# A change to a kernel

A Trainium2 kernel in raw Bass. Each change is traced through the code before it is run; then its result is given, and at the end why.

## The inputs

From the reference program:

~~~python
kernel_name = 'mk_decoder_postln_d2_seqx_r4_27cb67'
~~~

The reference program's inputs, by name, type and shape:

~~~text
x: float32 [2, 1024, 256]
ctx_1024: float32 [2, 77, 256]
mask_BxS2_ik0: int32 [2, 77]
mask_Bx1x1xS2_ff1: float32 [2, 1, 1, 77]
L0_attn_W_in: float32 [256, 256]
L0_attn_W_router: float32 [4, 256]
L0_attn_W_kv: float32 [256, 256]
L0_attn_W_beta: float32 [128, 256]
L0_attn_b_beta: float32 [4, 32]
L0_attn_W_q: float32 [32, 256]
L0_attn_W_out: float32 [256, 32]
L0_xattn_Wq: float32 [256, 256]
L0_xattn_bq: float32 [256]
L0_xattn_Wk: float32 [256, 256]
L0_xattn_bk: float32 [256]
L0_xattn_Wv: float32 [256, 256]
L0_xattn_bv: float32 [256]
L0_xattn_Wo: float32 [256, 256]
L0_xattn_bo: float32 [256]
L0_ffn_proj: float32 [256, 16]
L0_ffn_C1: float32 [16, 128]
L0_ffn_Win1: float32 [257, 128]
L0_ffn_Wout1: float32 [1024, 128]
L0_ffn_C2: float32 [16, 128]
L0_ffn_Win2: float32 [1025, 128]
L0_ffn_Wout2: float32 [256, 128]
L1_attn_W_qkv: float32 [256, 3072]
L1_attn_W_out: float32 [1024, 256]
L1_xattn_wq: float32 [256, 256]
L1_xattn_bq: float32 [256]
L1_xattn_wk: float32 [256, 256]
L1_xattn_bk: float32 [256]
L1_xattn_wv: float32 [256, 256]
L1_xattn_bv: float32 [256]
L1_xattn_wo: float32 [256, 256]
L1_xattn_bo: float32 [256]
L1_ffn_w_gate: float32 [704, 256]
L1_ffn_w_up: float32 [704, 256]
L1_ffn_w_down: float32 [256, 704]
~~~

## The kernel

This version passes the check below. Parts that the changes do not touch are left out, as marked.

~~~python
import concourse.bass as bass
from concourse import mybir
from contextlib import ExitStack
F32 = mybir.dt.float32
BF16 = mybir.dt.bfloat16
I32 = mybir.dt.int32
ALU = mybir.AluOpType
ACT = mybir.ActivationFunctionType
AX = mybir.AxisListType
P = 128
B, T, D = 2, 1024, 256
KT = D // P
NB, NS = 4, 32
GT = 256
NG = T // GT
GN = B * GT
TILES = GN // P
# ... lines 18 to 58 left out
class Room:
# ... lines 60 to 62 left out
    def sb(self, name, shape, dt=F32):
        return self.ctx.enter_context(self.nc.sbuf_tensor(f"{self.stage}_{name}", shape, dt))
    def ps(self, name, shape):
        return self.ctx.enter_context(self.nc.psum_tensor(f"{self.stage}_{name}", shape, F32))
    def sem(self, name):
        self.sems.append(self.ctx.enter_context(self.nc.semaphore(f"{self.stage}_{name}")))
# ... lines 69 to 75 left out
def constants(nc, ident, ones, blockmask, headmask, shift, corner, qmask):
    with ExitStack() as ctx:
# ... lines 78 to 82 left out
        def _(pool):
# ... lines 84 to 111 left out
class StepsIn:
# ... lines 113 to 127 left out
    def wait_stored(self, eng):
        for stored in self.stored:
            eng.wait_ge(stored, self.STORED * NG // 2)
# ... lines 131 to 137 left out
def project(nc, ident, shift, corner, qmask, xT, w_inT, w_krT, w_q4T, w_vT, w_betaT, b_beta, k_rows, coef_rows, gate_rows,
            w_last, qbd, steps_in):
    NKR = P + NB
    with ExitStack() as ctx:
# ... lines 142 to 173 left out
        def _(sp):
# ... lines 175 to 195 left out
            for g in range(NG):
                if g < NG - 2:
# ... lines 198 to 205 left out
        def _(pe):
# ... lines 207 to 216 left out
            for g in range(NG):
# ... lines 218 to 234 left out
                if g < NG - 1:
# ... lines 236 to 249 left out
        def _(act):
# ... lines 251 to 257 left out
            for g in range(NG):
# ... lines 259 to 267 left out
                if g < NG - 1:
# ... lines 269 to 275 left out
        def _(dve):
# ... lines 277 to 288 left out
            for g in range(NG):
# ... lines 290 to 360 left out
def alone(steps):
    for _ in steps:
        pass
class Chain:
    TILES = GT // P
# ... lines 366 to 373 left out
CTILES = Chain.TILES
# ... lines 375 to 384 left out
class Norm:
    LINKS = 3
    def __init__(self, ch, name, src, x, y, y_ready, half, free=None):
        self.ch, self.src, self.x, self.y, self.y_ready, self.free, self.half = ch, src, x, y, y_ready, free, half
        self.stats = ch.sb(name + "_stats", [P, CTILES, 6])
        self.mv, self.rstd, self.var = ch.sb(name + "_mv", [P, CTILES, 2]), ch.sb(name + "_rstd", [P, CTILES]), ch.sb(name + "_var", [P, CTILES])
        self.var_ready, self.rstd_ready, self.ready, self.links = (
            ch.sem(name + "_var_ready"), ch.sem(name + "_rstd_ready"), ch.sem(name + "_ready"), ch.sem(name + "_links"))
    def dve(self, dve, g):
        link = ChainLinks(dve, self.links, self.LINKS, g)
        if self.free and g > 0:
            dve.wait_ge(self.free, g * 16)
        dve.wait_ge(self.y_ready, g + 1)
        for j in range(CTILES):
            ins = dve.tensor_tensor(self.x[:, j, :], self.src[:, j, :], self.y(j), ALU.add)
        yield from link(ins)
        for j in range(CTILES):
            ins = dve.bn_stats(self.stats[:, j, :], self.x[:, j, :])
        yield from link(ins)
        for j in range(CTILES):
            ins = dve.bn_aggr(self.mv[:, j, :], self.stats[:, j, :])
        yield from link(ins)
        dve.tensor_scalar(self.var[:, :], self.mv[:, :, 1], LN_EPS, None, ALU.add).then_inc(self.var_ready, 1)
        yield
        dve.wait_ge(self.rstd_ready, g + 1)
        for j in range(CTILES):
            ins = dve.tensor_scalar(self.x[:, j, :], self.x[:, j, :], self.mv[:, j, 0:1], self.rstd[:, j:j + 1],
                                    ALU.subtract, ALU.mult)
        ins.then_inc(self.ready, 1)
        link.close()
    def pool(self, pool, g):
        pool.wait_ge(self.var_ready, g + 1)
        pool.tensor_tensor(self.rstd[:, :], self.var[:, :], self.half[:, 0:CTILES], ALU.pow).then_inc(self.rstd_ready, 1)
class Flip:
# ... lines 419 to 421 left out
    def pe(self, pe, g):
        pe.wait_ge(self.x_ready, g + 1)
        for k in range(KT):
            for j in range(CTILES):
                mm = pe.transpose(self.ch.banks[2][:, k * GT + j * P:k * GT + (j + 1) * P], self.x[:, j, k * P:(k + 1) * P], self.ident[:, :])
        mm.then_inc(self.flipped, 1)
    def act(self, act, g):
        act.wait_ge(self.flipped, g + 1)
        act.activation(self.xT[:, :, :], self.ch.banks[2][:, :].rearrange("p (k t) -> p k t", k=KT), ACT.Copy).then_inc(self.ready, 1)
class ContextWeights:
    LOADS = 16 * 11
    def __init__(self, room, name, keep_masked, ident, ones, blockmask, headmask):
        self.keep_masked = keep_masked
        self.ident, self.ones, self.blockmask, self.headmask = ident, ones, blockmask, headmask
        sb = lambda n, s, dt=F32: room.sb(f"{name}_{n}", s, dt)
# ... lines 437 to 517 left out
class CrossAttention:
    BANK_HEADS = ((0, 6), (6, 12), (12, 16))
    def __init__(self, ch, w):
# ... lines 521 to 523 left out
        self.top, self.wide_top, self.topT = sb("top", [P, CTILES, H]), sb("wide_top", [P, CTILES, P]), sb("topT", [P, GT])
# ... lines 525 to 529 left out
    def queries_pe(self, pe, g, xT, x_flipped):
        w, banks = self.w, self.ch.banks
        pe.wait_ge(x_flipped, g + 1)
        for f in range(KT):
            for k in range(KT):
                mm = pe.matmul(banks[3][:, f * GT:(f + 1) * GT], w.w[:, 0, k, f * P:(f + 1) * P], xT[:, k, :], start=(k == 0), stop=(k == KT - 1))
        mm.then_inc(self.q_made, 1)
    def queries_act(self, act, g):
        w, banks = self.w, self.ch.banks
        act.wait_ge(self.q_made, g + 1)
        for to in (self.qb, self.q):
            for f in range(KT):
                ins = act.activation(to[:, f, :], banks[3][:, f * GT:(f + 1) * GT], ACT.Identity, bias=w.bqk[:, 0, f:f + 1])
        ins.then_inc(self.q_ready, 1)
    def rough_pe(self, pe, g, j, norm3=None):
        w, b, banks = self.w, self.ch.b, self.ch.banks
        if j == 0:
            pe.wait_ge(self.q_ready, g + 1)
            if g > 0:
                pe.wait_ge(norm3.links, (g - 1) * norm3.LINKS + 1)
        else:
            pe.wait_ge(self.r_taken, g * (CTILES - 1) + j)
        for bank, (h0, h1) in zip(banks, self.BANK_HEADS):
            n = h1 - h0
            pe.matmul(bank[:, 0:n * S2], w.onesb[0:3, 0:P], bcast(w.bias3[0:3, b, :], 1, n), start=True, stop=False)
            for f in range(KT):
                lo, hi = max(h0, f * HF), min(h1, (f + 1) * HF)
                if lo < hi:
                    mm = pe.matmul(bank[:, (lo - h0) * S2:(hi - h0) * S2], self.qb[:, f, j * P:(j + 1) * P],
                                   w.rough_keys[:, f, b, lo - f * HF:hi - f * HF, :].rearrange("p h s -> p (h s)"), start=False, stop=(hi == h1))
        mm.then_inc(self.r_ready, 1)
    LINKS = 1 + 1
    def top_dve(self, dve, g, j, link):
        banks = self.ch.banks
        dve.wait_ge(self.r_ready, g * CTILES + (j + 1))
        for bank, (h0, h1) in zip(banks, self.BANK_HEADS):
            ins = dve.tensor_reduce(self.top[:, j, h0:h1], bank[:, 0:(h1 - h0) * S2].rearrange("p (h s) -> p h s", h=h1 - h0), AX.X, ALU.max)
        if j < CTILES - 1:
            ins.then_inc(self.r_taken, 1)
            return
        alone(link(ins))
        for j in range(CTILES):
            ins = dve.tensor_copy(self.wide_top[:, j, :].rearrange("p (c r) -> p c r", c=QUADS)[:, :, 0:2 * KT].rearrange("p c (f e) -> p f c e", f=KT),
                                  self.top[:, j, :].rearrange("p (f c e) -> p f c e", f=KT, c=QUADS))
        ins.then_inc(self.top_ready, 1)
    def turn_tops_pe(self, pe, g):
        pe.wait_ge(self.top_ready, g + 1)
        for j in range(CTILES):
# ... lines 578 to 615 left out
    def values_dve(self, dve, g, link):
# ... lines 617 to 619 left out
        alone(link(dve.reciprocal(rden, banks[1][:, :])))
        dve.tensor_tensor(self.aT[:, :, :].rearrange("p f t -> p (f t)"), banks[0][:, :], rden, ALU.mult).then_inc(self.a_ready, 1)
        link.close()
    def output_pe(self, pe, g):
        w = self.w
        pe.matmul(self.ch.banks[3][:, :], w.ones[0:1, 0:P], bcast(w.bvo[:, 1, :], 1, CTILES), start=True, stop=False)
        pe.wait_ge(self.a_ready, g + 1)
        for j in range(CTILES):
            for f in range(KT):
                mm = pe.matmul(self.ch.y(j), self.aT[:, f, j * P:(j + 1) * P], w.w[:, 3, f, :], start=False, stop=(j == CTILES - 1 and f == KT - 1))
        mm.then_inc(self.y_ready, 1)
class EntmaxWeights:
    OT = O1 // P
    LOADS = 16 * 9
    def __init__(self, room, name):
        sb, sem = (lambda n, s: room.sb(f"{name}_{n}", s)), (lambda n: room.sem(f"{name}_{n}"))
# ... lines 636 to 660 left out
class Beside:
    def __init__(self, *parts):
        self.parts, self.at = list(parts), None
    def until(self, step):
        while self.parts:
            base, part = self.parts[0]
            if self.at is None:
                self.at = base + next(part)
            if self.at > step:
                return
            slot = next(part, None)
# ... lines 672 to 689 left out
    def dve(self, dve, i, link, at):
        yield at
        dve.wait_ge(self.y_ready, i + 1)
        dve.bn_stats(self.stats[:, 0, :], self.y[0])
        yield at + 0.5
        ins = dve.bn_stats(self.stats[:, 1, :], self.y[1])
        yield from link(ins, at + 1)
        dve.bn_aggr(self.mv[:, 0, :], self.stats[:, 0, :])
        yield at + 1.5
        ins = dve.bn_aggr(self.mv[:, 1, :], self.stats[:, 1, :])
        yield from link(ins, at + 2)
        dve.tensor_scalar(self.var[:, :], self.mv[:, :, 1], LN_EPS, None, ALU.add).then_inc(self.var_ready, 1)
        yield at + 4
        dve.wait_ge(self.rstd_ready, i + 1)
        dve.scalar_tensor_tensor(self.low[:, :], self.mv[:, :, 0], -1.0, self.rstd[:, :], ALU.mult, ALU.mult).then_inc(self.low_ready, 1)
# ... lines 705 to 707 left out
    def act(self, act, i, at):
        yield at
        act.wait_ge(self.low_ready, i + 1)
        act.activation(self.x[:, 0, :], self.y[0], ACT.Identity, bias=self.low[:, 0:1], scale=self.rstd[:, 0:1])
        yield at + 1
        act.activation(self.x[:, 1, :], self.y[1], ACT.Identity, bias=self.low[:, 1:2], scale=self.rstd[:, 1:2]).then_inc(self.ready, 1)
class StepLayer:
# ... lines 715 to 717 left out
    def __init__(self, room, banks, acc, context, experts, ident, half, root, wout, xT_now, xT_last, read_summed, steps_in):
# ... lines 719 to 729 left out
        self.top, self.wide_top, self.topT = sb("top", [P, B, H]), sb("wide_top", [P, B, P]), sb("topT", [P, 2 * P])
# ... lines 731 to 749 left out
        self.z0_ready, self.h_made, self.h_ready, self.z2_made, self.z1_ready, self.y3_ready = (
            sem("z0_ready"), sem("h_made"), sem("h_ready"), sem("z2_made"), sem("z1_ready"), sem("y3_ready"))
# ... lines 752 to 758 left out
        self.norm3 = StepNorm(room, "st_norm3", self.x, [k[2][:, 0:D], k[3][:, 0:D]], self.y3_ready, half)
# ... lines 760 to 796 left out
    def pe(self, pe, i):
        w, ff, banks, y = self.w, self.f, self.banks, self.norm1.y
# ... lines 799 to 888 left out
        for n in range(4):
            yield self.H + 4 + n
            pe.wait_ge(self.h_ready, 4 * i + n + 1)
# ... lines 892 to 895 left out
        for j in range(B):
            pe.matmul(self.norm3.y[j], self.ident[:, :], self.x[:, j, :], start=True, stop=False)
        yield self.Z1 + 1
        pe.wait_ge(self.z1_ready, i + 1)
        for j in range(B):
            mm = pe.matmul(self.norm3.y[j], self.zT[:, 1, j * P:(j + 1) * P], ff.o2[:, :], start=False, stop=True)
        mm.then_inc(self.y3_ready, 1)
        yield from self.turn(pe, i, self.norm3, banks[4], self.TURN3)
    def act(self, act, i):
        w, ff, banks = self.w, self.f, self.banks
# ... lines 906 to 949 left out
        for n in range(4):
            yield self.H + 1 + n
            act.wait_ge(self.h_made, 4 * i + n + 1)
            act.activation(self.hT[:, 2 * n:2 * n + 2, :].rearrange("p o t -> p (o t)"), self.h_banks[n][:, :], ACT.Gelu).then_inc(self.h_ready, 1)
        yield from self.norm3.act(act, i, self.READ3 + 5)
# ... lines 955 to 959 left out
    def pool(self, pool, i):
# ... lines 961 to 966 left out
        self.norm3.pool(pool, i)
    def dve(self, dve, i, link):
        ff, banks = self.f, self.banks
# ... lines 970 to 979 left out
        for j in range(B):
            for n, (bank, (h0, h1)) in enumerate(zip(self.rough_banks[j], CrossAttention.BANK_HEADS)):
# ... lines 982 to 984 left out
                ins = dve.tensor_reduce(self.top[:, j, h0:h1], bank[:, 0:(h1 - h0) * S2].rearrange("p (h s) -> p h s", h=h1 - h0), AX.X, ALU.max)
# ... lines 986 to 988 left out
            ins = dve.tensor_copy(self.wide_top[:, j, :].rearrange("p (c r) -> p c r", c=QUADS)[:, :, 0:2 * KT].rearrange("p c (f e) -> p f c e", f=KT),
                                  self.top[:, j, :].rearrange("p (f c e) -> p f c e", f=KT, c=QUADS))
# ... lines 991 to 1080 left out
        yield from self.norm3.dve(dve, i, link, self.READ3)
class EarlyRows:
# ... lines 1083 to 1088 left out
    def __init__(self, room, banks, xT_now, turned, w_qkv, kq_rows, v_rows):
# ... lines 1090 to 1094 left out
        self.places = [place for _, places in self.WINDOWS for place in places]
    def load(self, sp, m):
        sp.dma_start(self.w[:, m % 2, :, :], self.w_qkv[m % PAIRS, :, :].rearrange("(k p) c -> p k c", p=P)).then_inc(self.w_loaded[m % 2], 16)
    def sp(self, sp, i):
        for k, (_, _, place) in enumerate(self.places):
# ... lines 1100 to 1108 left out
    def pe(self, pe, i):
        k = 0
        for end, places in self.WINDOWS:
            for bank, place, _ in places:
                to = self.banks[bank]
                n, (h, c) = i * self.N + k, divmod(k, 3)
                m = i * PAIRS + h
                w = self.w[:, m % 2, :, :]
                yield place
                if k == 0:
                    pe.wait_ge(self.turned, i + 1)
                if c == 0:
                    pe.wait_ge(self.w_loaded[m % 2], 16 * (m // 2 + 1))
                if n > 1:
                    pe.wait_ge(self.taken, n - 1)
                if c < 2:
                    for f in range(KT):
                        mm = pe.matmul(to[:, 0:B * ROUND], w[:, f, c * P:(c + 1) * P], self.xT[:, f, :, :].rearrange("p b t -> p (b t)"),
                                       start=(f == 0), stop=(f == KT - 1))
                else:
                    for b in range(B):
                        for f in range(KT):
                            mm = pe.matmul(to[:, b * P:(b + 1) * P], self.xT[:, f, b, :], w[:, f, 2 * P:3 * P], start=(f == 0), stop=(f == KT - 1))
                mm.then_inc(self.made, 1)
                k += 1
            yield end
            pe.wait_ge(self.taken, i * self.N + k)
    def act(self, act, i):
        for k, (bank, _, place) in enumerate(self.places):
            n = i * self.N + k
            yield place
            act.wait_ge(self.made, n + 1)
            if n >= self.SLOTS:
                act.wait_ge(self.stored[n % self.SLOTS], 16 * (n // self.SLOTS))
            act.activation(self.row[:, n % self.SLOTS, :], self.banks[bank][:, 0:B * ROUND], ACT.Copy).then_inc(self.taken, 1)
class Later:
    GAPS = ((0.5, 5), (3.5, 1), (6.5, 1), (8, 1), (27, 8), (48, 11), (59, 14), (73.5, 6), (90.5, 8), (98.5, 2), (108.5, 6))
    def __init__(self, room, ident, ones, blockmask, headmask):
        self.context = ContextWeights(room, "xa", True, ident, ones, blockmask, headmask)
# ... lines 1148 to 1154 left out
    def dve_steps(self, dve, spare):
# ... lines 1156 to 1159 left out
        for ins, last in fp4.setup_dve_steps(dve, work):
            if last:
# ... lines 1162 to 1171 left out
    def dve(self, dve, spare):
        steps = self.dve_steps(dve, spare)
        for slot, n in self.GAPS:
            yield slot
            for _ in range(n):
                next(steps, None)
        for _ in steps:
            pass
def mix_layer(nc, ident, ones, blockmask, headmask, steps_in, gate_rows, qbd, w_last, x_in, w_outT, xattn_w, ctxT, mask, ffn_w,
# ... lines 1181 to 1184 left out
    with ExitStack() as ctx:
# ... lines 1186 to 1206 left out
        context = ContextWeights(room, "xa", False, ident, ones, blockmask, headmask)
# ... lines 1208 to 1223 left out
        def _(sp):
# ... lines 1225 to 1228 left out
            def store(i):
                sp.wait_ge(layer.norm3.ready, i + 1)
# ... lines 1231 to 1265 left out
        def _(dve):
# ... lines 1267 to 1321 left out
        def _(act):
# ... lines 1323 to 1365 left out
        def _(pool):
# ... lines 1367 to 1369 left out
        def _(pe):
# ... lines 1371 to 1433 left out
def self_attention(nc, ident, ones, xT, w, w_qkv, kq_rows, v_rows, aT_rows):
# ... lines 1435 to 1445 left out
    with ExitStack() as ctx:
# ... lines 1447 to 1466 left out
        class Fills:
            def __init__(self, n, first, last):
                self.names = [f for f in FILLS if not (first and f == "DEN0") and not (last and f in AHEAD)]
# ... lines 1470 to 1491 left out
        def _(sp):
# ... lines 1493 to 1504 left out
            def moves(h, n, b, first, last):
                fills = Fills(n, first, last)
                if not last:
# ... lines 1508 to 1533 left out
        def _(pe):
# ... lines 1535 to 1593 left out
            def pair(n, b, first, last):
                fills, other = Fills(n, first, last), 1 - b
                for hf in range(2):
                    hp = n * 2 + hf
                    behind = not (first and hf == 0)
                    more = not (last and hf == 1)
                    of, to = (b, 1) if hf == 0 else (other, 0)
                    def rough_next(r):
                        if more:
                            rough_scores(hp + 1, of, to, r)
                    if hf == 1 and not last:
# ... lines 1605 to 1613 left out
                    if hf == 0 and not last:
# ... lines 1615 to 1633 left out
                    if hf == 0 and not last:
# ... lines 1635 to 1639 left out
                    if more:
# ... lines 1641 to 1651 left out
        def _(act):
# ... lines 1653 to 1682 left out
            def pair(n, b, first, last):
                fills, other = Fills(n, first, last), 1 - b
                for hf in range(2):
                    hp = n * 2 + hf
                    fresh = first and hf == 0
                    rows = hf == 0 and not last
# ... lines 1689 to 1712 left out
        def _(pool):
# ... lines 1714 to 1725 left out
            def pair(n, b, first, last):
# ... lines 1727 to 1741 left out
        def _(dve):
# ... lines 1743 to 1745 left out
            def top(hp, r, of=rough):
                t, kh = divmod(r, 2)
                dve.wait_ge(rough_ready, hp * NROUGH + (r + 1))
                dve.tensor_reduce(tops[:, kh, t, :], of[:, :, :], AX.X, ALU.max).then_inc(rough_taken, 1)
# ... lines 1750 to 1763 left out
            for r in range(NROUGH):
                top(0, r, first_rough[r % 2])
            join_tops(0)
            lay_shift(ahead, "TOP0")
            def pair(n, b, first, last):
                fills = Fills(n, first, last)
                for hf in range(2):
                    hp = n * 2 + hf
                    behind = not (first and hf == 0)
                    more = not (last and hf == 1)
# ... lines 1774 to 1776 left out
                    if more:
                        for r in range(4):
                            top(hp + 1, r)
                        for i in range(4):
                            piece(i)
                            top(hp + 1, 4 + i)
# ... lines 1783 to 1849 left out
class QuantiseRoom:
# ... lines 1851 to 1853 left out
    def small(sb, name, n):
        return [sb(name + "_" + s, [P, n // BLK]) for s in ("amax", "scale", "inv")]
# ... lines 1856 to 1876 left out
class Fp4FFN:
# ... lines 1878 to 1880 left out
    PARTS = 2 * CTILES
    def __init__(self, ch, w):
        self.ch, self.w = ch, w
        sb, sem = (lambda n, s: ch.sb("ff_" + n, s)), (lambda n: ch.sem("ff_" + n))
        self.xq, self.xqT = sb("xq", [P, CTILES, D]), sb("xqT", [P, KT, GT])
        self.gate, self.h, self.hq, self.hqT = sb("gate", [P, FI]), sb("h", [P, FI]), sb("hq", [P, FI]), sb("hqT", [P, CTILES, self.FT, P])
        self.work = QuantiseRoom(sb("n", [P, FI]), sb("e", [P, FI]), *QuantiseRoom.small(ch.sb, "q", FI))
        self.xq_ready, self.x_flipped, self.xT_ready, self.gu_ready, self.gate_ready, self.h_ready = (
            sem("xq_ready"), sem("x_flipped"), sem("xT_ready"), sem("gu_ready"), sem("gate_ready"), sem("h_ready"))
        self.hq_ready, self.h_flipped, self.hT_ready, self.y_ready, self.x_links, self.h_links = (
            sem("hq_ready"), sem("h_flipped"), sem("hT_ready"), sem("y_ready"), sem("x_links"), sem("h_links"))
    def round_dve(self, dve, g, x, x_ready):
        link = ChainLinks(dve, self.x_links, Fp4Weights.QLINKS, g)
        dve.wait_ge(x_ready, g + 1)
        for ins, last in quantise(dve, self.work, self.xq[:, :, :], x[:, :, :]):
            if last:
# ... lines 1897 to 1900 left out
    def turn_x_pe(self, pe, g):
        pe.wait_ge(self.xq_ready, g + 1)
        for k in range(KT):
            for j in range(CTILES):
# ... lines 1905 to 1909 left out
    def gate_up_pe(self, pe, g, j):
# ... lines 1911 to 1913 left out
        else:
            pe.wait_ge(self.h_ready, g * CTILES + j)
# ... lines 1916 to 1921 left out
    def gate_act(self, act, g, j):
        banks = self.ch.banks
        act.wait_ge(self.gu_ready, g * CTILES + (j + 1))
        act.activation(self.gate[:, 0:self.SPLIT], banks[0][:, :], ACT.Silu)
        act.activation(self.gate[:, self.SPLIT:FI], banks[1][:, 0:self.REST], ACT.Silu).then_inc(self.gate_ready, 1)
    def hidden_dve(self, dve, g, j):
        link = ChainLinks(dve, self.h_links, Fp4Weights.QLINKS, g * CTILES + j)
        banks = self.ch.banks
        dve.wait_ge(self.gate_ready, g * CTILES + (j + 1))
        up = self.SPLIT - self.REST
        dve.tensor_tensor(self.h[:, 0:up], self.gate[:, 0:up], banks[1][:, self.REST:self.SPLIT], ALU.mult)
        dve.tensor_tensor(self.h[:, up:FI], self.gate[:, up:FI], banks[2][:, 0:FI - up], ALU.mult).then_inc(self.h_ready, 1)
        yield
        dve.wait_ge(self.h_ready, g * CTILES + (j + 1))
        for ins, last in quantise(dve, self.work, self.hq[:, :], self.h[:, :],
                                  (self.h_flipped, g * self.PARTS + 2 * j) if j > 0 else None):
            if last:
                ins.then_inc(self.hq_ready, 1)
            else:
                yield from link(ins)
        link.close()
    def turn_hidden_pe(self, pe, g, j, part, bank):
        if part == 0:
            pe.wait_ge(self.hq_ready, g * CTILES + (j + 1))
        if bank == 3 and j + part > 0:
            pe.wait_ge(self.hT_ready, g * self.PARTS + 2 * j + part)
        for r in range(3):
            c0 = (3 * part + r) * P
            size = min(P, FI - c0)
            mm = pe.transpose(self.ch.banks[bank][0:size, r * P:(r + 1) * P], self.hq[:, c0:c0 + size], self.w.ident[:, :])
        mm.then_inc(self.h_flipped, 1)
    def turn_hidden_act(self, act, g, j, part, bank):
        act.wait_ge(self.h_flipped, g * self.PARTS + (2 * j + part + 1))
        from_, whole = self.ch.banks[bank], 3 - part
        ins = act.activation(self.hqT[:, j, 3 * part:3 * part + whole, :].rearrange("p r t -> p (r t)"), from_[:, 0:whole * P], ACT.Copy)
        if part == 1:
            ins = act.activation(self.hqT[0:FI % P, j, 5, :], from_[0:FI % P, 2 * P:3 * P], ACT.Copy)
        ins.then_inc(self.hT_ready, 1)
    def down_pe(self, pe, g, j):
        if j == 0:
            pe.wait_ge(self.gate_ready, g * CTILES + CTILES)
        pe.wait_ge(self.hT_ready, g * self.PARTS + 2 * j + 2)
        for r in range(self.FT):
            size = min(P, FI - r * P)
            mm = pe.matmul(self.ch.y(j, 0), self.hqT[0:size, j, r, :], self.w.wdT[0:size, r, :], start=(r == 0), stop=(r == self.FT - 1))
        if j == CTILES - 1:
            mm.then_inc(self.y_ready, 1)
def second_layer(nc, ident, later, x_rows, aT_rows, w_o, out):
    CT = AH * AD // P
    with ExitStack() as ctx:
        room = Room(nc, ctx, "two")
        banks = [room.ps(f"bank{i}", [P, 512]) for i in range(8)]
        half, wo, w_loaded = room.sb("half", [P, CTILES]), room.sb("wo", [P, CT, D]), room.sem("w_loaded")
        context, fp4 = later.context, later.fp4
        fp4.turned_room(room, "ff", banks[4:8], ident)
        class Sublayers:
            def __init__(self, b):
                self.ch = ch = Chain(room, b, banks[4 * b:4 * b + 4])
                self.x1, self.x, self.xT = ch.sb("x1", [P, CTILES, D]), ch.sb("x", [P, CTILES, D]), ch.sb("xT", [P, KT, GT])
                self.aT, self.y1 = ch.sb("aT", [P, CT, GT]), ch.sb("y1", [P, CTILES, D])
# ... lines 1982 to 1984 left out
                self.flip1 = Flip(ch, "flip1", self.x1, self.norm1.ready, self.xT, ident)
                self.xa = CrossAttention(ch, context)
                self.norm2 = Norm(ch, "norm2", self.x1, self.x, lambda j: ch.y(j), self.xa.y_ready, half, self.stored)
                self.ff = Fp4FFN(ch, fp4)
                self.norm3 = Norm(ch, "norm3", self.x, self.x, lambda j: ch.y(j, 0), self.ff.y_ready, half)
            def attended_pe(self, pe, g, j):
# ... lines 1991 to 1994 left out
                if j == CTILES - 1:
                    mm.then_inc(self.y1_made, 1)
            def attended_act(self, act, g):
                act.wait_ge(self.y1_made, g + 1)
                act.activation(self.y1[:, :, :].rearrange("p j c -> p (j c)"), self.ch.banks[1][:, :], ACT.Copy).then_inc(self.y1_ready, 1)
            def queries_pe(self, pe, g):
                self.xa.queries_pe(pe, g, self.xT, self.flip1.ready)
            def norm1_dve(self, dve, g):
                dve.wait_ge(self.in_loaded, 16 * g + 16)
                yield from self.norm1.dve(dve, g)
            def links(self, dve, g):
                return ChainLinks(dve, self.xa.links, self.xa.LINKS, g)
            def round_dve(self, dve, g):
                yield from self.norm2.dve(dve, g)
                yield
                yield from self.ff.round_dve(dve, g, self.x, self.norm2.ready)
        one, two = chains = [Sublayers(b) for b in range(B)]
        block = ctx.enter_context(nc.Block())
        @block.sync
        def _(sp):
            def load_a(g, c):
                sp.dma_start(c.aT[:, :, :], aT_rows[:, c.ch.b, bass.ts(g, GT)].rearrange("(c p) t -> p c t", p=P)).then_inc(c.a_loaded, 16)
            def load_x(g, c):
                sp.dma_start(c.x1[:, :, :], x_rows[c.ch.b, bass.ts(g, GT), :].rearrange("(j p) c -> p j c", p=P)).then_inc(c.in_loaded, 16)
            sp.dma_start(wo[:, :, :], w_o.rearrange("(k p) c -> p k c", p=P)).then_inc(w_loaded, 16)
            for c in chains:
                load_a(0, c)
            for c in chains:
                load_x(0, c)
            for g in range(NG):
                if g + 1 < NG:
                    for c in chains:
                        sp.wait_ge(c.y1_made, g + 1)
                        load_a(g + 1, c)
                    for c in chains:
                        sp.wait_ge(c.norm2.ready, g + 1)
                        load_x(g + 1, c)
                for c in chains:
                    sp.wait_ge(c.norm3.ready, g + 1)
                    sp.dma_start(out[c.ch.b, bass.ts(g, GT), :].rearrange("(j p) c -> p j c", p=P), c.x[:, :, :]).then_inc(c.stored, 16)
            for c in chains:
                sp.wait_ge(c.stored, 16 * NG)
        @block.tensor
        def _(pe):
            fp4.setup_pe(pe)
            pe.wait_ge(w_loaded, 16)
            for c in chains:
                for j in range(CTILES):
                    c.attended_pe(pe, 0, j)
            for c in chains:
                c.flip1.pe(pe, 0)
            for c in chains:
                c.queries_pe(pe, 0)
            one.xa.rough_pe(pe, 0, 0)
            for g in range(NG):
                more = g + 1 < NG
                one.xa.rough_pe(pe, g, 1)
                two.xa.rough_pe(pe, g, 0, two.norm3)
                one.xa.turn_tops_pe(pe, g)
                one.xa.scores_pe(pe, g, 0, (0,))
                two.xa.rough_pe(pe, g, 1)
                one.xa.scores_pe(pe, g, 0, (1,))
                two.xa.turn_tops_pe(pe, g)
                two.xa.scores_pe(pe, g, 0)
                one.xa.scores_pe(pe, g, 1)
                two.xa.scores_pe(pe, g, 1)
                one.xa.values_pe(pe, g)
                two.xa.values_pe(pe, g)
                one.xa.output_pe(pe, g)
                two.xa.output_pe(pe, g)
                if more:
                    one.attended_pe(pe, g + 1, 0)
                    one.attended_pe(pe, g + 1, 1)
                one.ff.turn_x_pe(pe, g)
                if more:
                    two.attended_pe(pe, g + 1, 0)
                    pe.wait_ge(one.y1_ready, g + 2)
                one.ff.gate_up_pe(pe, g, 0)
                if more:
                    two.attended_pe(pe, g + 1, 1)
                two.ff.turn_x_pe(pe, g)
                if more:
# ... lines 2077 to 2102 stand in the diff
            fp4.setup_act(act)
            for c in chains:
                c.attended_act(act, 0)
            for c in chains:
                c.flip1.act(act, 0)
            for c in chains:
                c.xa.queries_act(act, 0)
            for g in range(NG):
                more = g + 1 < NG
                for c in chains:
                    c.xa.turn_tops_act(act, g)
                for f in range(KT):
                    for c in chains:
                        c.xa.scores_act(act, g, f)
                for c in chains:
                    if more:
# ... lines 2119 to 2138 stand in the diff
                c.norm1.pool(pool, 0)
            for g in range(NG):
                for c in chains:
                    c.norm2.pool(pool, g)
                if g + 1 < NG:
                    for c in chains:
                        c.norm1.pool(pool, g + 1)
                for c in chains:
                    c.norm3.pool(pool, g)
        @block.vector
        def _(dve):
            def next_norm(c, g):
                if g + 1 < NG:
                    alone(c.norm1_dve(dve, g + 1))
            def top(c, g, j):
                c.xa.top_dve(dve, g, j, c.xa_links)
            dve.memset(half[:, :], -0.5)
            for c in chains:
                dve.memset(c.xa.wide_top[:, :, :], 0.0)
            for c in chains:
                alone(c.norm1_dve(dve, 0))
            last = iter(())
# ... lines 2161 to 2169 stand in the diff
                top(two, g, 1)
                for c in chains:
                    c.xa.values_dve(dve, g, c.xa_links)
                for c in chains:
                    alone(c.round_dve(dve, g))
# ... lines 2175 to 2184 stand in the diff
def program(nc, a, outs):
    with ExitStack() as ctx:
        room = Room(nc, ctx, "all")
        ident, ones = room.sb("ident", [P, P]), room.sb("ones", [P, P])
        blockmask, headmask = room.sb("blockmask", [P, HF]), room.sb("headmask", [P, HF, P])
        later = Later(Room(nc, ctx, "late"), ident, ones, blockmask, headmask)
        later_in = ([a["x1_w" + c] for c in "qkvo"] + [a["x1_b" + c] for c in "qkvo"], a["ctxT"], a["mask1"],
                    [a["w_gate"], a["w_up"], a["w_down"]])
        keep_ctx = ExitStack()
        keep = Room(nc, keep_ctx, "keep")
        xT_last, w_pair = keep.sb("xT", [P, KT, B, T - EARLY]), keep.sb("w_pair", [P, KT, 3 * P])
        mixer_ctx = ExitStack()
        mixer = Room(nc, mixer_ctx, "mixer")
        w_last = mixer.sb("w_last", [P, B])
        shift, corner, qmask = mixer.sb("shift", [P, P]), mixer.sb("corner", [P, P]), mixer.sb("qmask", [P, 4])
        qbd = mixer.sb("qbd", [P, T * B])
        def scratch(name, *shape):
            return nc.dram_tensor(name, shape, F32, kind="Internal").ap()
        k_rows = scratch("k_rows", NB, B, T, KROW)
        coef_rows, gate_rows = scratch("coef_rows", NCH, P, NCOEF * B * CH), scratch("gate_rows", P, T, B)
        x_rows, aT_rows = scratch("x_rows", B, T, D), scratch("aT_rows", AH * AD, B, T)
        kq_rows, v_rows = scratch("kq_rows", PAIRS, 2, P, B, EARLY), scratch("v_rows", B, EARLY, PAIRS * P)
        steps_in = StepsIn(mixer, k_rows, coef_rows)
        mixer_ctx.callback(mixer.clear_sems)
        constants(nc, ident, ones, blockmask, headmask, shift, corner, qmask)
        project(nc, ident, shift, corner, qmask, a["xT"], a["w_inT"], a["w_krT"], a["w_q4T"], a["w_vT"], a["w_betaT"], a["b_beta"],
                k_rows, coef_rows, gate_rows, w_last, qbd, steps_in)
        mix_layer(nc, ident, ones, blockmask, headmask, steps_in, gate_rows, qbd, w_last, a["x"], a["w_outT"],
                  [a["x0_w" + c] for c in "qkvo"] + [a["x0_b" + c] for c in "qkvo"], a["ctxT"], a["mask0"],
                  [a["ff_" + n] for n in ("proj", "C1", "Win1", "Wout1", "C2", "Win2", "Wout2")], x_rows, xT_last, a["w_qkv"], w_pair, kq_rows, v_rows, later, later_in)
        mixer_ctx.close()
        self_attention(nc, ident, ones, xT_last, w_pair, a["w_qkv"], kq_rows, v_rows, aT_rows)
        keep_ctx.close()
        second_layer(nc, ident, later, x_rows, aT_rows, a["w_o"], outs[0])
def layout(v):
    import numpy as np
    wkv = v["L0_attn_W_kv"].reshape(NB, 2, NS, D)
    qkv = v["L1_attn_W_qkv"].reshape(D, PAIRS, 2 * AD, 3)
    one, two = "L0_xattn_", "L1_xattn_"
    lay = {
        "x": v["x"], "xT": np.transpose(v["x"], (2, 0, 1)), "ctxT": np.transpose(v["ctx_1024"], (2, 0, 1)),
        "mask0": v["mask_BxS2_ik0"], "mask1": v["mask_Bx1x1xS2_ff1"].reshape(B, S2),
        "w_inT": v["L0_attn_W_in"].T,
        "w_krT": np.concatenate([wkv[:, 0].reshape(P, D), v["L0_attn_W_router"]], 0).T,
        "w_q4T": np.concatenate([v["L0_attn_W_q"]] * 4, 0).T,
        "w_vT": wkv[:, 1].reshape(P, D).T, "w_betaT": v["L0_attn_W_beta"].T,
        "b_beta": v["L0_attn_b_beta"].reshape(P, 1), "w_outT": v["L0_attn_W_out"].T,
    }
    for i, c in enumerate("qkvo"):
        lay["x0_w" + c], lay["x0_b" + c] = v[one + "W" + c].T, v[one + "b" + c]
        lay["x1_w" + c], lay["x1_b" + c] = v[two + "w" + c], v[two + "b" + c]
    for name in ("x0_bq", "x0_bk", "x1_bq", "x1_bk"):
        lay[name] = lay[name].reshape(KT, P).T
    for name, t in (("proj", 0), ("C1", 0), ("Win1", 0), ("Wout1", 1), ("C2", 0), ("Win2", 0), ("Wout2", 1)):
        lay["ff_" + name] = v["L0_ffn_" + name].T if t else v["L0_ffn_" + name]
    lay["w_qkv"] = np.transpose(qkv, (1, 0, 3, 2)).reshape(PAIRS, D, 3 * P)
    lay["w_o"] = v["L1_attn_W_out"]
    lay["w_gate"], lay["w_up"], lay["w_down"] = v["L1_ffn_w_gate"], v["L1_ffn_w_up"], v["L1_ffn_w_down"]
    return lay
def kernel(**inputs):
    import numpy as np
    import concourse.bacc as bacc
    from concourse import mybir as mb
    from concourse.bass_utils import run_bass_kernel_spmd
    nc = bacc.Bacc("TRN2", target_bir_lowering=False, num_devices=1)
    arrays, args = {}, {}
    for name, value in layout(inputs).items():
        arrays[f"in_{name}"] = np.ascontiguousarray(value)
        args[name] = nc.dram_tensor(f"in_{name}", value.shape, mb.dt.from_np(value.dtype), kind="ExternalInput").ap()
    outs = [nc.dram_tensor(f"out_{i}", s, F32, kind="ExternalOutput").ap() for i, s in enumerate(OUTS)]
    program(nc, args, outs)
    r = run_bass_kernel_spmd(nc, [arrays], core_ids=[0])
    got = tuple(r.results[0][f"out_{i}"] for i in range(len(OUTS)))
    return got[0] if len(got) == 1 else got
~~~

## The check

Each version is built for the chip and then run in the instruction-level simulator with its race detector on. The run must end, and the outputs must be finite and agree with the reference within bounds. A version can fail by a data race, a semaphore race, a deadlock, NaN or inf, wrong values, a read of memory that it has not written, or a refusal by the build. The simulator fills memory that was never written with NaN and refuses most reads of bytes that still belong to an earlier tile. The race detector takes semaphore waits and drains, with what follows from them, as order. Queue order serves between TensorE's matmuls and transposes, except in the row-tile case below; on another engine it does not order a compute instruction's write after an earlier compute instruction's read, whatever the distance. It also counts as data races, when nothing orders them, two engines on one PSUM bank and 32-partition quadrant, reads included; two matmuls from different row tiles of one tiling mode into one bank and quadrant; and two Pool instructions in which different Q7 cores both read or both write the same 16 partitions, the cores being counted from each operand's start partition. A wait on an engine's compute instruction covers its earlier compute instructions. Most reads of SBUF or PSUM bytes last written under another tensor's name are refused, padding included.

## Change 1, to the kernel above

~~~diff
--- before.py
+++ after.py
@@ -2077,26 +2077,29 @@
                     pe.wait_ge(two.y1_ready, g + 2)
                 two.ff.gate_up_pe(pe, g, 0)
                 one.ff.gate_up_pe(pe, g, 1)
+                for part in range(2):
+                    one.ff.turn_hidden_pe(pe, g, 0, part, 3)
+                one.ff.down_pe(pe, g, 0)
+                if more:
+                    pe.wait_ge(one.ff.h_ready, (g + 1) * CTILES)
+                    one.flip1.pe(pe, g + 1)
+                    pe.wait_ge(one.ff.hT_ready, g * one.ff.PARTS + 2)
+                    one.queries_pe(pe, g + 1)
                 two.ff.gate_up_pe(pe, g, 1)
                 for part in range(2):
-                    for c in chains:
-                        c.ff.turn_hidden_pe(pe, g, 0, part, 3)
-                one.ff.down_pe(pe, g, 0)
+                    one.ff.turn_hidden_pe(pe, g, 1, part, 1 + part)
+                one.ff.down_pe(pe, g, 1)
+                for part in range(2):
+                    two.ff.turn_hidden_pe(pe, g, 0, part, 3)
                 two.ff.down_pe(pe, g, 0)
-                one.ff.turn_hidden_pe(pe, g, 1, 0, 3)
-                one.ff.turn_hidden_pe(pe, g, 1, 1, 1)
                 if more:
-                    one.flip1.pe(pe, g + 1)
+                    one.xa.rough_pe(pe, g + 1, 0, one.norm3)
                     pe.wait_ge(two.ff.h_ready, (g + 1) * CTILES)
                     two.flip1.pe(pe, g + 1)
-                one.ff.down_pe(pe, g, 1)
-                if more:
-                    for c in chains:
-                        c.queries_pe(pe, g + 1)
-                two.ff.turn_hidden_pe(pe, g, 1, 0, 1)
-                two.ff.turn_hidden_pe(pe, g, 1, 1, 2)
-                if more:
-                    one.xa.rough_pe(pe, g + 1, 0, one.norm3)
+                    pe.wait_ge(two.ff.hT_ready, g * two.ff.PARTS + 2)
+                    two.queries_pe(pe, g + 1)
+                for part in range(2):
+                    two.ff.turn_hidden_pe(pe, g, 1, part, 1 + part)
                 two.ff.down_pe(pe, g, 1)
         @block.scalar
         def _(act):
@@ -2119,20 +2122,22 @@
                         c.attended_act(act, g + 1)
                     c.ff.turn_x_act(act, g)
                     c.ff.gate_act(act, g, 0)
-                for c in chains:
-                    c.ff.gate_act(act, g, 1)
+                one.ff.gate_act(act, g, 1)
                 for part in range(2):
-                    for c in chains:
-                        c.ff.turn_hidden_act(act, g, 0, part, 3)
-                one.ff.turn_hidden_act(act, g, 1, 0, 3)
-                one.ff.turn_hidden_act(act, g, 1, 1, 1)
+                    one.ff.turn_hidden_act(act, g, 0, part, 3)
                 if more:
-                    for c in chains:
-                        c.flip1.act(act, g + 1)
-                    for c in chains:
-                        c.xa.queries_act(act, g + 1)
-                two.ff.turn_hidden_act(act, g, 1, 0, 1)
-                two.ff.turn_hidden_act(act, g, 1, 1, 2)
+                    one.flip1.act(act, g + 1)
+                    one.xa.queries_act(act, g + 1)
+                two.ff.gate_act(act, g, 1)
+                for part in range(2):
+                    one.ff.turn_hidden_act(act, g, 1, part, 1 + part)
+                for part in range(2):
+                    two.ff.turn_hidden_act(act, g, 0, part, 3)
+                if more:
+                    two.flip1.act(act, g + 1)
+                    two.xa.queries_act(act, g + 1)
+                for part in range(2):
+                    two.ff.turn_hidden_act(act, g, 1, part, 1 + part)
         @block.gpsimd
         def _(pool):
             for c in chains:
@@ -2161,9 +2166,8 @@
             for g in range(NG):
                 for c in chains:
                     c.xa_links = c.links(dve, g)
-                top(one, g, 0)
-                for _ in range(4):
-                    next(last, None)
+                if g == 0:
+                    top(one, g, 0)
                 top(one, g, 1)
                 top(two, g, 0)
                 alone(last)
@@ -2175,10 +2179,12 @@
                 next_norm(one, g)
                 alone(one.ff.hidden_dve(dve, g, 0))
                 next_norm(two, g)
+                alone(one.ff.hidden_dve(dve, g, 1))
                 alone(two.ff.hidden_dve(dve, g, 0))
-                alone(one.ff.hidden_dve(dve, g, 1))
+                alone(one.norm3.dve(dve, g))
+                if g + 1 < NG:
+                    top(one, g + 1, 0)
                 alone(two.ff.hidden_dve(dve, g, 1))
-                alone(one.norm3.dve(dve, g))
                 last = two.norm3.dve(dve, g)
             alone(last)
 OUTS = [(B, T, D)]
~~~

### Trace

1. Hunks in the diff's order.
 - PE: chain one's work for tile 0 (turn, down), its flip and its queries now come before `two.ff.gate_up_pe(pe, g, 1)`. Chain two follows as a block, and `one.xa.rough_pe(pe, g + 1, 0, one.norm3)` comes before two's flip. Banks 0 to 3 of each chain; semaphores h_ready, hT_ready, hq_ready, norm3.links. Part 0 of one's tile 1 moves from bank 3 to bank 1, and part 1 from bank 1 to bank 2.
 - ACT: reordered to match; same banks.
 - DVE loop head: `top(one, g, 0)` only at g = 0; the four `next(last, None)` calls are removed.
 - DVE loop tail: one.hidden 1 before two.hidden 0; one.norm3 and `top(one, g + 1, 0)` before two.hidden 1.

 Constants: GT=256, CTILES=2, T=1024 so NG=4, PARTS=4, Norm.LINKS=3.

2. PE, g=0, chain one. `turn_hidden_pe(pe, 0, 0, part, 3)`: part 0 waits hq_ready 1, part 1 waits hT_ready 0+0+1 = 1. ACT issues one.gate_act(0,1), then both turn acts, so hT_ready reaches 2. `down_pe(0,0)` waits gate_ready 2 and hT_ready 2, then writes bank 0, whose gate columns ACT has read by gate_ready 2. That order holds.

3. Does the flip overwrite bank 2 while the hidden product is still being read from it? `pe.wait_ge(one.ff.h_ready, (g + 1) * CTILES)` waits 2, raised by the tensor_tensor that reads `banks[2][:, 0:FI - up]` for j=1. DVE reaches it after hidden(one,0) and next_norm(two,0). The latter needs two.y1_ready 2, which the PE itself waited for before two.gate_up 0, and its pool step follows norm2's. hidden(one,1) needs gate_ready 2, which ACT gives after gu_ready 2. The wait is reachable and covers bank 2.

4. Queries into bank 3 of one: the previous reader is ACT's turn of tile 0 part 1, covered by `pe.wait_ge(one.ff.hT_ready, g * one.ff.PARTS + 2)` = 2. queries_pe also waits flip1.ready 2, so ACT has finished reading bank 2. The later turn of part 1 into bank 2, which has no wait of its own (`if bank == 3`), is therefore ordered after the flip's read. Part 0 into bank 1 waits hq_ready 2, which follows DVE's read of bank 1 and, through gate_ready, ACT's. No conflict there.

5. two.gate_up(0,1) is preceded by a wait on two.h_ready 1: `pe.wait_ge(self.h_ready, g * CTILES + j)`. DVE reaches hidden(two,0) after hidden(one,1), whose quantise waits one.h_flipped 2, already issued on PE by then. So this goes on. ACT issues two.gate_act(0,1) after one.queries_act, needing gu_ready 2 of two: PE has it queued after one's queries. Consistent.

6. one.down(0,1) waits hT_ready 4; ACT's two acts for tile 1 follow two.gate_act(0,1). PE had issued those transposes first. y_ready of one becomes 1. Two's tile 0 then goes through bank 3 and hT_ready 2, and two.down(0,0) runs.

7. `one.xa.rough_pe(pe, 1, 0, one.norm3)` waits q_ready 2 and norm3.links (1-1)*3+1 = 1. DVE runs `alone(one.norm3.dve(dve, 0))` after hidden(two,0); its y_ready 1 comes from step 6, and its first `yield from link(ins)` follows the adds that read bank 0. Banks 1 and 2 were last read by ACT's turns, covered by hT_ready 4 in down. Then `top(one, 1, 0)` waits r_ready 1*2+1 = 3, which this rough supplies. For j=0 top_dve returns before it touches `link`, so the stale `c.xa_links` from g=0 does no harm. `r_taken` becomes 2.

8. Two's end of g=0: PE waits two.h_ready 2; DVE reaches hidden(two,1) after top(one,1,0), with gate_ready 2 and h_flipped 2 both available. Flip, hT_ready 2, queries, turns into banks 1 and 2 and down all follow on PE, and ACT's order agrees. So g=0 completes, and DVE executes `last = two.norm3.dve(dve, g)`.

9. What has been issued for two.norm3 at that point? `Norm.dve` contains `yield`, so it is a generator: the assignment issues no instruction. In the old code `for _ in range(4): next(last, None)` stepped it after top(one, g, 0), issuing the adds and link increments before top(two, g, 0). Those calls are gone. Is anything else left that steps it early enough? The new head for g=1 is: the links made, `if g == 0` false, `top(one, g, 1)`, `top(two, g, 0)`, `alone(last)`. The generator is first stepped by `alone(last)`.

10. PE at g=1: `one.xa.rough_pe(pe, g, 1)` waits r_taken 1*1+1 = 2, already there from step 7. Next, `two.xa.rough_pe(pe, g, 0, two.norm3)`: g > 0, so `pe.wait_ge(norm3.links, (g - 1) * norm3.LINKS + 1)` = 1. two.norm3.links is still 0, since the norm's only increments come from its own generator (`ChainLinks(dve, self.links, self.LINKS, g)`). ChainLinks' body is left out, but no instruction of the generator can have been issued before its first step.

11. DVE at g=1: `top(one, 1, 1)` waits r_ready 4, which one.rough(1,1) supplies, and it completes; its link concerns one.xa.links only. Then `top(two, 1, 0)` waits two.r_ready `g * CTILES + (j + 1)` = 3. That count is raised only by the last matmul of two.rough(1,0), which the PE queues behind its wait for links 1. The adds that would give links 1 sit behind top(two,1,0) on DVE.
 PE waits for DVE and DVE waits for PE. Could an earlier r_ready count fill it? At g=0 two gave 2 increments, so the value is 2, below 3. The cycle is closed on every schedule.

12. Remaining places. At the end, g=3, `more` is false, so flips, queries and rough are skipped on both PE and ACT, and `if g + 1 < NG` skips the top; counts agree. Reuse of hq by hidden(one, g+1, 0) follows one.norm3's wait on y_ready, so no race shows there. one's top tile 0 is rewritten after DVE has waited on PE work that follows top_ready, so that write is ordered too.

13. Weighing: the bank moves are covered by hT_ready, flip1.ready and hq_ready, and no unordered access was found in the first trip. The certain fault is at g=1: two.rough waits for two.norm3.links 1 while DVE sits in top(two,1,0), ahead of `alone(last)`. The forecast is a deadlock between TensorE and VectorE at the second group.

Verdict before the run: it deadlocks (chance of passing: 3 in 100).

### Result

The version deadlocked.

~~~text
DeadlockException: Deadlock detected!
simulate(): machine quiescent with 78 timeline(s) still parked — deadlock:
  core 0 I-30540: parked on SemWait { wait: SyncWait { sync_type: semaphore, id: 175, ant_name: Some("two_norm3_ready1"), wait_mode: sem_ge_imm, wait_value: Some(1), wait_reg: None }, receive_overhead_ns: 0 }
  core 0 I-31076: parked on SemWait { wait: SyncWait { sync_type: semaphore, id: 174, ant_name: Some("two_norm3_links1"), wait_mode: sem_ge_imm, wait_value: Some(1), wait_reg: None }, receive_overhead_ns: 29 }
~~~

## Trying a fix

Steps 9 to 11 found this cycle. Semaphore 174, `two_norm3_links1`, wanting 1, is step 10's TensorE wait; semaphore 175, `two_norm3_ready1`, wanting 1, fits the store at `g` = 0. The generator must be stepped before `top(two, g, 0)`. Only two of 78 parked timelines are shown.

~~~diff
--- before.py
+++ after.py
@@ -2169,4 +2169,6 @@
                 if g == 0:
                     top(one, g, 0)
+                for _ in range(4):
+                    next(last, None)
                 top(one, g, 1)
                 top(two, g, 0)
~~~

The four steps issue chain two's adds and the first link before `top(two, g, 0)`. Their `y_ready` comes from `two.ff.down_pe(pe, g, 1)`, which the PE issues before either rough product of the next group, so no new cycle closes. The moved `top(one, g + 1, 0)` stays. At `g` = 0 the empty iterator makes the calls harmless. A race in later groups, hidden by the deadlock, is the remaining risk; the bank reuse traced so far appears covered. Chance of passing: 90 in 100.

The patched version passed the check.

The pass confirms that `two_norm3_links1` now rises before `top(two, g, 0)`, and shows no race in later groups in the simulator; the patched version was not run on a chip. It cures the fault, giving up the change's removal of the four calls. In the forecast, "before either rough product of the next group" is false: `one.xa.rough_pe(pe, g + 1, 0, one.norm3)` comes before `two.ff.down_pe(pe, g, 1)`.

## Why change 1 failed

The deciding rule comes from the code: two in-order streams deadlock when each waits for an increment queued behind the other's wait. Before the change, the loop of `next(last, None)` calls kept the producer ahead of the wait. A chip would hang too (not run); the Trainium skill's page on debugging hangs lists unsatisfiable semaphore waits as a cause.

The trace in hindsight. The forecast was right. Steps 9 to 11 decided it, and they hold.

Steps 2 and 7 place `ch.y(j, 0)` in bank 0, though the body of `y` is left out. Step 10 rests on `ChainLinks`, also left out, and says so.

The deadlock alone settles nothing about races in later trips. The patched version, which keeps the reordering on the PE and ACT, passed, so the bank questions of steps 3, 4 and 7 and the buffer reuse of step 12 are closed for the simulator.

To carry over. When a change moves or removes the calls that step a Python generator emitting engine instructions, find where its first instruction is now issued, and check that no earlier wait on that engine depends on a consumer of its increments.
